# A change to a kernel

A Trainium2 kernel in Tile. Each change is traced through the code before it is run; then its result is given, and at the end why.

## The inputs

From the reference program:

~~~python
kernel_name = 'mk_hybrid_d1_jaxref_r4_6a0e86'
~~~

The reference program's inputs, by name, type and shape:

~~~text
L0_attn_a_x: float32 [4, 1024, 256]
L0_attn_a_w_qkv: float32 [768, 256]
L0_attn_a_w_gated: float32 [256, 256]
L0_attn_a_w_proj: float32 [256, 256]
L0_attn_a_gn_weight: float32 [256]
L0_attn_a_gn_bias: float32 [256]
L0_attn_b_time_maa_x: float32 [256]
L0_attn_b_time_maa_wkvrg: float32 [5, 256]
L0_attn_b_tm_w1: float32 [256, 160]
L0_attn_b_tm_w2: float32 [5, 32, 256]
L0_attn_b_time_decay: float32 [256]
L0_attn_b_td_w1: float32 [256, 64]
L0_attn_b_td_w2: float32 [64, 256]
L0_attn_b_time_faaaa: float32 [16, 16]
L0_attn_b_Wr: float32 [256, 256]
L0_attn_b_Wk: float32 [256, 256]
L0_attn_b_Wv: float32 [256, 256]
L0_attn_b_Wg: float32 [256, 256]
L0_attn_b_Wo: float32 [256, 256]
L0_attn_b_ln_w: float32 [256]
L0_attn_b_ln_b: float32 [256]
L0_ffn_Wg: float32 [8, 256]
L0_ffn_bg: float32 [8]
L0_ffn_w1: float32 [8, 512, 256]
L0_ffn_w2: float32 [8, 256, 256]
~~~

## The kernel

This version passes the check below. Parts that the changes do not touch are left out, as marked.

~~~python
from contextlib import ExitStack
import numpy as np
import concourse.bass as bass
import concourse.tile as tile
from concourse import mybir
from concourse.ap import dram_disjoint_views
from concourse._compat import with_exitstack
F32 = mybir.dt.float32
I32 = mybir.dt.int32
AF = mybir.ActivationFunctionType
ALU = mybir.AluOpType
AX = mybir.AxisListType
P = 128
B, T, C = 4, 1024, 256
KC = C // P
BLK = 512
NB = T // BLK
NT = BLK // P
H, D = 16, 16
GH = P // D
E = 8
DFF = 512
EPS = 1e-5
NEG = -3.0e38
GRP = 4
NBLK = B * NB
TT = NBLK * NT
NSL = 2 * TT + E - 1
HB = NBLK // 2
HT = HB * NT
FULL = 2 * HT - E + 1
W = C + 4
N_OUT = 2 * TT * P
O_ID = 0
O_KEY = O_ID + P
O_TRI = O_KEY + E
# ... lines 37 to 43 stand in the diff
O_CAUSAL = 0
O_GAMMA = O_CAUSAL + P
O_PAR = O_GAMMA + KC * P
N_RET = O_PAR + 2
N_AVG = P
O_SEL = 0
O_SUM = O_SEL + 4 * 32
N_CORE = O_SUM + P
O_CEN = 0
O_VAR = O_CEN + P
O_REP = O_VAR + KC * 32
N_TAIL = O_REP + KC * P
A_RET = N_KEEP
A_AVG = A_RET + N_RET
A_CORE = A_AVG + N_AVG
A_TAIL = A_CORE + N_CORE
A_PICK = A_TAIL + N_TAIL
N_CONST = A_PICK + 4 * P
V_GNW, V_GNB, V_MAAX, V_MAA, V_DECAY, V_U, V_LNW, V_LNB = 0, 1, 2, 3, 8, 9, 10, 11
N_VEC = 12
@with_exitstack
def hybrid_kernel(
    ctx: ExitStack,
    tc: tile.TileContext,
    x: bass.AP,
    rope: bass.AP,
    consts: bass.AP,
    vecs: bass.AP,
    w_qkv: bass.AP,
    w_gated: bass.AP,
# ... lines 74 to 88 left out
):
    nc = tc.nc
    mm = nc.tensor.matmul
    F = bass.MemoryType.PSUM
    def pool(name, side="left"):
        return tc.alloc_tile_pool(name=name, bufs=1, side=side, reuse_waits="tile")
    def banks(name):
        return tc.alloc_tile_pool(name=name, bufs=1, space=F, reuse_waits="tile")
    keep = pool("keep")
    small = tc.alloc_tile_pool(name="small", bufs=4)
    ps = banks("ps")
    def psum(shape, name, tag="mm"):
        t = ps.tile([P, 512], F32, name=name, tag=tag, bufs=3 if tag == "mm" else 1)
        n = int(np.prod(shape[1:]))
        if len(shape) == 2:
            return t[:, :n]
        return t[:, :n].rearrange("p (a b) -> p a b", b=shape[2])
    cst = keep.tile([P, N_KEEP], F32, name="cst")
    nc.sync.dma_start(out=cst, in_=consts[:, 0:N_KEEP])
    res = {}
    def load_x(b):
        for k in range(NB):
            r = keep.tile([P, NT, C], F32, name=f"res{b}_{k}", tag=f"res{b}_{k}")
            nc.sync.dma_start(
                out=r, in_=x[b, k * BLK : (k + 1) * BLK, :].rearrange("(i p) c -> p i c", p=P)
            )
            res[b * NB + k] = r
    load_x(0)
    vec = keep.tile([P, KC, N_VEC], F32, name="vec")
    nc.sync.dma_start(out=vec, in_=vecs.rearrange("p (k n) -> p k n", k=KC))
    ident = cst[:, O_ID : O_ID + P]
    key = cst[:, O_KEY : O_KEY + E]
# ... lines 121 to 127 stand in the diff
    mhalf = keep.tile([P, NT], F32, name="mhalf")
    nc.gpsimd.memset(mhalf, -0.5)
    eps = keep.tile([P, 1], F32, name="eps")
    nc.gpsimd.memset(eps, EPS)
    def weight(src, name, where):
        n = src.shape[1]
        t = where.tile([P, KC, n], F32, name=name)
        nc.sync.dma_start(out=t, in_=src.rearrange("(k p) n -> p k n", p=P))
        return t
    def inv_sqrt(o, var, n, name, scale=1.0):
        t = small.tile([P, n], F32, name=name, tag=f"var{n}", bufs=2)
        nc.gpsimd.tensor_scalar(t, var, scale, EPS, ALU.mult, ALU.add)
        nc.gpsimd.tensor_tensor(o, t, mhalf[:, :n], ALU.pow)
    def stats_of(r, rstd, shift, who):
        mv = small.tile([P, NT, 2], F32, name=f"{who}mv", tag="mv")
        for i in range(NT):
            st = small.tile([P, 6], F32, name=f"{who}st", tag="st")
            nc.vector.bn_stats(st, r[:, i, :])
            nc.vector.bn_aggr(mv[:, i, :], st)
        inv_sqrt(rstd, mv[:, :, 1], NT, f"{who}ve")
        nc.gpsimd.tensor_scalar(shift, mv[:, :, 0], -1.0, None, ALU.mult)
        nc.gpsimd.tensor_tensor(shift, shift, rstd, ALU.mult)
    def across(xn, n, out, who):
        tp = psum([P, 2 * KC, P], f"{who}xtp").rearrange("p (i k) t -> p i k t", k=KC)
        for i in range(2):
            for k in range(KC):
                nc.tensor.transpose(tp[:, i, k, :], xn(2 * n + i)[:, k * P : (k + 1) * P], ident)
        nc.scalar.copy(out.rearrange("p k (i t) -> p i k t", i=2), tp)
    def project_part(zT, w, i, who):
        op = psum([P, 2, C], f"{who}op")
# ... lines 158 to 164 left out
    def retention(pt, pa, wide, wqkv, wgate, wproj):
        CH = T // P
# ... lines 167 to 171 left out
        slots = []
        for n in range(3):
            t = pa.tile([P, H, 2 * D], F32, name=f"a_vz{n}")
            nc.gpsimd.memset(t, 0.0)
            slots.append(t)
        def normed(bk):
            r = res[bk]
            rstd = small.tile([P, NT], F32, name="a_rstd", tag="rstd")
            shift = small.tile([P, NT], F32, name="a_shift", tag="shift")
            stats_of(r, rstd, shift, "a_")
            xn = pa.tile([P, NT, C], F32, name="a_xn", tag="a_xn", bufs=1)
            for i in range(NT):
                nc.vector.tensor_scalar(
                    xn[:, i, :], r[:, i, :], rstd[:, i : i + 1], shift[:, i : i + 1],
# ... lines 186 to 200 left out
        def table(i):
# ... lines 202 to 253 left out
        def results(i):
# ... lines 255 to 287 left out
        def spread_in(b):
            st = small.tile([P, KC, NB, 6], F32, name="a_stats", tag="a_stats", bufs=2)
            mv = small.tile([P, KC, 2], F32, name="a_gmv", tag="a_gmv", bufs=2)
            for g in range(KC):
                for k in range(NB):
# ... lines 293 to 307 left out
        def scale_of(b):
# ... lines 309 to 313 left out
            rstd = small.tile([P, KC], F32, name="a_rs", tag="a_rs", bufs=2)
            inv_sqrt(rstd, var, KC, "a_gve")
            scale = small.tile([P, KC], F32, name="a_scale", tag="a_scale", bufs=2)
            nc.vector.tensor_mul(scale, rstd, vec[:, :, V_GNW])
            shift = small.tile([P, KC], F32, name="a_shift", tag="a_shift", bufs=2)
            nc.vector.tensor_mul(shift, mean, scale)
            nc.vector.tensor_sub(shift, vec[:, :, V_GNB], shift)
            for k in range(NB):
                bk = b * NB + k
                for g in range(KC):
                    yn = pt.tile([P, BLK], F32, name="a_yn", tag="a_yn", bufs=2)
                    nc.scalar.activation(
                        yn, yT[b][:, g, k * BLK : (k + 1) * BLK], AF.Identity,
                        scale=scale[:, g : g + 1], bias=shift[:, g : g + 1],
                    )
                    nc.gpsimd.tensor_mul(gT[bk][:, g, :], yn, gT[bk][:, g, :])
        def plan(step, f, *a):
            fill[max(step, 0)].append((f, a))
        for bk in range(1, NBLK):
            for n in range(2):
                plan(bk * NT - 4 + n, turned, bk, n)
        for bk in range(NBLK):
            for m in range(KC):
                plan(bk * NT + 1 + m, gate, bk, m)
        for b in range(B):
            end = (b + 1) * CH
            plan(end, mean_of, b)
            plan(end + 1, scale_of, b)
            for k in range(NB):
                for i in range(0, NT, 2):
                    plan(end + 3 + k * NT // 2 + i // 2, lambda bk, i: add_part(
                        project_part(gT[bk], wproj, i, "a_"), res[bk], i), b * NB + k, i)
        def begin():
            table(0)
            table(1)
# ... lines 349 to 354 left out
            turn(0)
        def rest(i):
            for f, a in fill[i]:
                f(*a)
        def step(i):
            if i + 2 < N:
                table(i + 2)
            scores(i)
            if i + 1 < N:
                turn(i + 1)
            if i + 2 < N:
                products(i + 2)
            rest(i)
            if i % NT == 0 and i // NT + 2 < NBLK:
                normed(i // NT + 2)
            results(i)
            if i % CH == CH - 1:
                spread_in(i // CH)
        return begin, step, rest
    class Piece:
        def __init__(self, moe, start, blocks, prev=None):
            self.moe, self.start, self.prev = moe, start, prev
            self.apart = prev is None and moe.layer == 1
            self.nt = blocks * NT
        def sm(self, shape, name, dt=F32, bufs=1):
            t = ph.tile([P, int(np.prod(shape))], dt, name=name, tag=name, bufs=bufs)
            shape = [self.nt if n == HT else n for n in shape]
            t = t[:, : int(np.prod(shape))]
            return t if len(shape) == 1 else t.rearrange("p (a b) -> p a b", b=shape[1])
        def block(self, n):
            if n == 0:
                self.logit = self.sm([HT, E], "m_logit")
                self.rstd = self.sm([HT], "m_rstd", bufs=2)
                self.shift = self.sm([HT], "m_shift", bufs=2)
            cols = slice(n * NT, (n + 1) * NT)
            stats_of(res[self.start + n], self.rstd[:, cols], self.shift[:, cols], "m_")
        def normed(self, xn, i):
            nc.scalar.activation(
                xn, res[self.start + i // NT][:, i % NT, :], AF.Identity,
                scale=self.rstd[:, i : i + 1], bias=self.shift[:, i : i + 1],
            )
        def tokens(self, n):
            xn = self.xn = [ph.tile([P, C], F32, name="m_xn", tag="m_xn", bufs=4) for i in range(NT)]
            for i in range(NT):
                self.normed(xn[i], n * NT + i)
        def turned(self):
            tT = self.tT = ph.tile([P, KC, BLK], F32, name="m_tT", tag="m_tT", bufs=1)
            for m in range(2):
                across(lambda i: self.xn[i], m, tT[:, :, 2 * m * P : (2 * m + 2) * P], "m_")
        def logits(self, n):
            self.tokens(n)
            self.turned()
            self.product()
        def product(self):
            tT = self.tT
            lp = self.lp = psum([P, NT, E], "m_lp")
            for i in range(NT):
                for c in range(KC):
                    mm(lp[:, i, :], lhsT=tT[:, c, i * P : (i + 1) * P], rhs=wr[:, c, :],
                       start=(c == 0), stop=(c == KC - 1))
        def biased(self, n):
            nc.vector.tensor_add(
                self.logit[:, n * NT : (n + 1) * NT, :], self.lp,
                bias.unsqueeze(1).to_broadcast([P, NT, E]),
            )
        def route(self):
# ... lines 421 to 426 left out
        def tmp(self, shape, name):
            if not self.apart:
                return self.sm(shape, name)
            n = int(np.prod(shape))
# ... lines 431 to 433 left out
        def routing(self):
            sm, tmp, logit, nt = self.sm, self.tmp, self.logit, self.nt
            def wide(t):
                return t.unsqueeze(2).to_broadcast([P, nt, E])
            def per(t, n=nt):
                return t.unsqueeze(1).to_broadcast([P, n, E])
            def each(t, n=nt):
                return t.unsqueeze(2).to_broadcast([P, E, n])
            if self.apart:
                self.bank("m_choice")
            tops, hots, wheres = [], [], []
            cur = logit
            eq = tmp([HT, E], "m_eq")
            for n in range(2):
                top = (tmp, sm)[n]([HT], f"m_top{n}")
                nc.vector.tensor_reduce(top, cur, AX.X, ALU.max)
                nc.vector.tensor_tensor(eq, cur, wide(top), ALU.is_equal)
                nc.vector.tensor_mul(eq, eq, per(key))
                where = sm([HT], f"m_where{n}")
                nc.vector.tensor_reduce(where, eq, AX.X, ALU.max)
                hot = (tmp, sm)[n]([HT, E], f"m_hot{n}")
                nc.vector.tensor_tensor(hot, eq, wide(where), ALU.is_equal)
                if n == 0:
                    cur = tmp([HT, E], "m_rest")
                    nc.vector.scalar_tensor_tensor(cur, hot, NEG, logit, ALU.mult, ALU.add)
                tops.append(top)
                wheres.append(where)
                hots.append(hot)
                if n == 0:
                    yield
            both = sm([HT, E], "m_both")
            nc.vector.tensor_add(both, hots[0], hots[1])
            dif = tmp([HT], "m_dif")
            nc.vector.tensor_sub(dif, tops[1], tops[0])
            tag = self.tag = sm([HT, 4], "m_tag", bufs=2)
            nc.vector.tensor_scalar(
                tag[:, :, 3], wheres[0], -1.0, float(E), ALU.mult, ALU.add)
            ex = sm([HT], "m_ex")
            nc.scalar.activation(ex, dif, AF.Exp)
            if self.apart:
                hot = sm([HT, E], "m_hot0")
                nc.scalar.copy(hot, hots[0])
                hots[0] = hot
            yield
            both = both.rearrange("p i e -> p e i")
            rp = psum([P, 512], "m_rank")
            self.room, self.col = rp, 2 * nt * E
            rank, cnt = (rp[:, n * nt * E : (n + 1) * nt * E].rearrange(
                "p (e i) -> p e i", e=E) for n in range(2))
            mm(rank, lhsT=before, rhs=both, start=True, stop=True)
            mm(cnt, lhsT=every, rhs=both, start=True, stop=True)
            nc.vector.tensor_copy(tag[:, :, 2], dest[:, self.start * NT : self.start * NT + nt])
            yield
            if self.apart:
                each_cnt = sm([E, HT], "m_cnt")
                nc.scalar.copy(each_cnt, cnt)
            else:
                each_cnt = cnt
            run = tmp([E, HT], "m_run")
            nc.vector.tensor_tensor_scan(
                run.rearrange("p e i -> p (e i)"), chains[nt], cnt.rearrange("p e i -> p (e i)"),
                0.0, ALU.mult, ALU.add,
            )
            den = tmp([HT], "m_den")
            nc.vector.tensor_scalar_add(den, ex, 1.0)
            nc.vector.reciprocal(tag[:, :, 0], den)
            nc.vector.scalar_tensor_tensor(
                tag[:, :, 1], den, -2.0, tag[:, :, 0], ALU.add, ALU.mult)
            def pages(t, total, n, op=ALU.is_gt, first=0):
                more = (ph if n == HT else px).tile([P, E, n], F32, name="m_more", tag=f"m_more{n}")
                nc.vector.tensor_tensor(
                    more, each(total, n), steps[:, first : first + n].unsqueeze(1).to_broadcast(
# ... lines 506 to 508 left out
            def firsts(name, count, start):
                behind = sm([E], f"{name}_behind")
                nc.vector.tensor_tensor_scan(behind, every[:, 0:E], count, start, ALU.mult, ALU.add)
                t = sm([E], name)
                nc.vector.tensor_sub(t, behind, count)
                return t, behind[:, E - 1 : E]
            def begins(name, first, cap):
                t = sm([E], name)
                nc.vector.scalar_tensor_tensor(t, first, float(P), cap, ALU.mult, ALU.subtract)
                return t
            prev, last = self.prev, run[:, :, nt - 1]
            part, rise, low = tmp([E], "m_part"), tmp([E], "m_rise"), tmp([E], "m_low")
            cap = sm([E], "m_cap")
            if prev is None:
                self.order = 0
                full = pages(tmp([E], "m_whole"), last, HT, ALU.is_ge, 1)
                self.pages = pages(sm([E], "m_pages0"), last, HT)
# ... lines 526 to 532 left out
                self.counts = sm([E], "m_counts0")
# ... lines 534 to 537 left out
            else:
                k = self.order = prev.order + 1
                self.counts = sm([E], f"m_counts{k}")
                nc.vector.tensor_add(self.counts, prev.counts, last)
                self.pages = pages(sm([E], f"m_pages{k}"), self.counts, TT)
                nc.vector.tensor_sub(part, self.pages, prev.pages)
                f, self.used = firsts(f"m_first{k + 1}", part, prev.used)
                self.segments = prev.segments + [f]
                nc.vector.tensor_scalar_mul(cap, prev.pages, float(P))
                high = begins("m_high", f, cap)
                nc.vector.tensor_sub(rise, high, prev.open)
                nc.vector.tensor_add(cap, cap, prev.open)
                nc.vector.tensor_add(low, prev.open, prev.counts)
                self.open = sm([E], f"m_open{k}")
                nc.vector.scalar_tensor_tensor(
                    self.open, part, 0.0, rise, ALU.is_gt, ALU.mult)
                nc.vector.tensor_add(self.open, self.open, prev.open)
            if not self.apart:
                yield
            off = sm([E, HT], "m_off")
            nc.vector.tensor_sub(off, run, each_cnt)
            nc.vector.tensor_add(off, off, each(low))
            slot = cnt if self.apart else sm([E, HT], "m_eq")
            nc.vector.tensor_add(slot, rank, off)
            new = sm([E, HT], "m_rest")
            nc.vector.tensor_tensor(new, slot, each(cap), ALU.is_ge)
            nc.vector.tensor_mul(new, new, each(rise))
            nc.vector.tensor_add(slot, slot, new)
            if not self.apart:
                yield
            self.at = []
            for n in range(2):
                t = sm([HT, E], "m_rest")
                nc.vector.tensor_mul(t, hots[n], slot.rearrange("p e i -> p i e"))
                f = tmp([HT], f"m_atf{n}")
                nc.vector.tensor_reduce(f, t, AX.X, ALU.add)
                a = sm([HT], f"m_at{n}", I32, bufs=2)
                nc.vector.tensor_copy(a, f)
                self.at.append(a)
        def table(self, k):
            moe = self.moe
            lo, n = (0, FULL) if self.prev is None else (FULL, NSL - FULL)
            where = ph if lo == 0 else px
            at = number[:, lo : lo + n]
            if k == 0:
                moe.expert_of = where.tile([P, n], F32, name="m_of", tag=f"m_of{lo}")
            of, f = moe.expert_of, self.segments[k]
            reach = where.tile([P, n, E - 1], F32, name="m_reach", tag=f"m_reach{lo}")
            nc.vector.tensor_tensor(
                reach, at.unsqueeze(2).to_broadcast([P, n, E - 1]),
                f[:, 1:E].unsqueeze(1).to_broadcast([P, n, E - 1]), ALU.is_ge)
            if k == 0:
                nc.vector.tensor_reduce(of, reach, AX.X, ALU.add)
            else:
                more = px.tile([P, n], F32, name="m_ofs", tag="m_ofs")
                nc.vector.tensor_reduce(more, reach, AX.X, ALU.add)
                nc.vector.tensor_add(of, of, more)
                nc.vector.tensor_scalar(more, at, f[:, 0:1], -float(E - 1), ALU.is_ge, ALU.mult)
                nc.vector.tensor_add(of, of, more)
            if k == 0 and lo == 0 or self.start + self.nt // NT == NBLK and k == self.order + 1:
                ofi = where.tile([P, n], I32, name="m_ofi", tag=f"m_ofi{lo}")
                nc.vector.tensor_copy(ofi, of)
                for j in range(n):
                    moe.ofi[lo + j] = ofi[0:1, j : j + 1]
                moe.ofs.append((lo, of))
        def send(self, i):
            row = ph.tile([P, W], F32, name="m_row", tag="m_row", bufs=6)
            self.normed(row[:, 0:C], i)
            nc.scalar.copy(row[:, C:W], self.tag[:, i, :])
            for n in range(2):
                nc.gpsimd.indirect_dma_start(
                    out=self.moe.sends[2 * (self.start * NT + i) + n][:, :],
                    out_offset=bass.IndirectOffsetOnAxis(ap=self.at[n][:, i : i + 1], axis=0),
# ... lines 611 to 617 stand in the diff
            self.slots = tc.dram_tile([NSL * P, W], F32, name=f"xg_all{layer}")
# ... lines 619 to 627 stand in the diff
            self.group = {lo + i: (g, i) for g, (lo, n) in enumerate(self.groups) for i in range(n)}
        def get(self, g):
            lo, n = self.groups[g]
            src = self.early if g > 1 and lo < FULL else self.slots
            t = self.xg[g] = px.tile([P, GRP, W], F32, name="m_xg", tag="m_xg", bufs=2)
            nc.sync.dma_start(
                out=t[:, 0:n, :],
                in_=src[lo * P : (lo + n) * P, :].rearrange("(j p) c -> p j c", p=P),
            )
        def fetch(self, j):
            g, i = self.group[j]
            if i == 0:
                self.get(g)
            tp = px2.tile([P, KC, P], F32, name="m_xtp", tag="m_xtp", bufs=2)
            for c in range(KC):
                nc.tensor.transpose(tp[:, c, :], self.xg[g][:, i, c * P : (c + 1) * P], ident)
            self.xt[j] = px.tile([P, KC, P], F32, name="m_xt", tag="m_xt", bufs=2)
            nc.scalar.copy(self.xt[j], tp)
        def up(self, j):
            hp = psum([P, DFF], "m_hp")
            for c in range(KC):
                mm(hp, lhsT=self.xt[j][:, c, :],
                   rhs=w1a[:, bass.ds(self.ev[j], 1), c, :].rearrange("p o n -> p (o n)"),
                   start=(c == 0), stop=(c == KC - 1))
            sg = px.tile([P, C], F32, name="m_sg", tag="m_sg", bufs=2)
            nc.scalar.activation(sg, hp[:, 0:C], AF.Silu)
            self.act[j] = px.tile([P, C], F32, name="m_a", tag="m_a", bufs=2)
            nc.vector.tensor_mul(self.act[j], hp[:, C : 2 * C], sg)
            g, i = self.group[j]
            if i == 0:
                n = self.groups[g][1]
                tags = self.xg[g][:, 0:n, C:W]
                lo, of = self.ofs[0 if j < FULL else 1]
                second = px.tile([P, GRP], F32, name="m_second", tag="m_second", bufs=2)[:, 0:n]
                p = self.share[g] = px.tile([P, GRP], F32, name="m_share", tag="m_share", bufs=2)
                to = self.to[g] = px.tile([P, GRP], I32, name="m_to", tag="m_to", bufs=2)
                nc.vector.tensor_tensor(
                    second, tags[:, :, 3], of[:, j - lo : j - lo + n], ALU.not_equal)
                nc.vector.tensor_mul(p[:, 0:n], tags[:, :, 1], second)
                nc.vector.tensor_add(p[:, 0:n], p[:, 0:n], tags[:, :, 0])
                nc.vector.scalar_tensor_tensor(
                    second, second, float(TT * P), tags[:, :, 2], ALU.mult, ALU.add)
# ... lines 670 to 681 left out
            for c in range(KC):
                mm(op, lhsT=self.aT[j][:, c, :],
                   rhs=w2a[:, bass.ds(self.ev[j], 1), c, :].rearrange("p o n -> p (o n)"),
                   start=(c == 0), stop=(c == KC - 1))
            g, i = self.group[j]
            y = px.tile([P, C], F32, name="m_y", tag="m_y", bufs=4)
            nc.scalar.activation(y, op, AF.Copy, scale=self.share[g][:, i : i + 1])
            nc.gpsimd.indirect_dma_start(
                out=self.scatters[j][:, :],
                out_offset=bass.IndirectOffsetOnAxis(ap=self.to[g][:, i : i + 1], axis=0),
                in_=y, in_offset=None,
            )
        def expert(self, j):
            self.ev[j] = nc.tensor.value_load(self.ofi[j], min_val=0, max_val=E - 1)
        def tiles(self, extra):
            self.fetch(0)
            self.expert(0)
            for j in range(NSL + 2):
                if j + 1 < NSL:
                    self.fetch(j + 1)
                if j < NSL:
                    self.up(j)
                if j + 1 < NSL:
                    self.expert(j + 1)
                if 0 <= j - 1 < NSL:
                    self.turn(j - 1)
                if j > 1:
                    self.down(j - 2)
                for f, *a in extra.get(j, ()):
                    f(*a)
# ... lines 712 to 718 stand in the diff
            )
        def take(self, i):
            bk = i // NT
            r = res[bk][:, i % NT, :]
            for n in range(2):
                nc.vector.tensor_add(r, self.rows[i][:, n, :], r)
            self.done(bk, i % NT)
        def join(self, n):
            bk, c = divmod(n, 2)
            row = c * TT * P + bk * BLK
            nc.gpsimd.dma_start(
                out=res[bk],
                in_=self.results[row : row + BLK, :].rearrange("(i p) c -> p i c", p=P),
                accum_op=ALU.add,
            )
        def done(self, bk, i):
            if self.layer == 1 and i == NT - 1:
                b, k = divmod(bk, NB)
                nc.sync.dma_start(
                    out=out[b, k * BLK : (k + 1) * BLK, :].rearrange("(i p) c -> p i c", p=P),
                    in_=res[bk],
                )
    def rwkv(pi, w):
        st = [dict() for _ in range(NBLK)]
        vds = [[tc.dram_tile([P, 2 * BLK], F32, name=f"v_all{n}{g}") for g in range(KC)]
               for n in range(2)]
        def half(where, name, bufs=2):
            return where.tile([P, BLK], F32, name=name, tag=name, bufs=bufs)
        def full(where, name, bufs=2, n=BLK):
            return where.tile([P, KC, n], F32, name=name, tag=name, bufs=bufs)
        def stats(j):
            d = st[j]
            r = res[j]
            d["rstd"] = small.tile([P, NT], F32, name="w_rstd", tag="rstd")
            d["shift"] = small.tile([P, NT], F32, name="w_shift", tag="shift")
            stats_of(r, d["rstd"], d["shift"], "w_")
        def normed(j):
            d = st[j]
            r = res[j]
            if "rstd" not in d:
                stats(j)
            rstd, shift = d["rstd"], d["shift"]
            xn = d["xn"] = pi.tile([P, NT, C], F32, name="w_xn", tag="w_xn", bufs=1)
            for i in range(NT):
                nc.scalar.activation(xn[:, i, :], r[:, i, :], AF.Identity,
                                     scale=rstd[:, i : i + 1], bias=shift[:, i : i + 1])
            xT = d["xT"] = full(pi, "w_xT", n=BLK + 1)
            if j % NB == 0:
# ... lines 767 to 778 left out
        def mix(j, part):
            d = st[j]
            if part == 0:
                dst, lo, n = half(pi, "w_m0", 1), 0, P
            else:
                dst, lo, n = pi.tile([32, BLK], F32, name="w_m1", tag="w_m1", bufs=1), P, 32
            d["m", part] = dst
            mp = psum([P, BLK], "w_mp")
            for c in range(KC):
                mm(mp[:n, :], lhsT=w["tm_now"][:, c, lo : lo + n], rhs=d["now"][:, c, :],
                   start=(c == 0), stop=False)
            for c in range(KC):
                mm(mp[:n, :], lhsT=w["tm_old"][:, c, lo : lo + n], rhs=d["xT"][:, c, 0:BLK],
                   start=False, stop=(c == KC - 1))
            nc.scalar.activation(dst, mp[:n, :], AF.Tanh)
        def deltas(j, parts):
            d = st[j]
            dps = []
            def product(f, c):
# ... lines 798 to 801 left out
                dps.append((f, c, dp))
            def mixed():
                for f, c, dp in dps:
# ... lines 805 to 808 left out
                    if f in (0, 2) and j >= NBLK - 2:
# ... lines 810 to 893 left out
        def ready(j, n, h):
# ... lines 895 to 898 left out
            if j % NB == 0:
# ... lines 900 to 903 left out
        def run(j, n, h, between=()):
# ... lines 905 to 908 left out
            for q in range(2):
                nc.vector.tensor_tensor_scan(
                    s[:, q, 1 : BLK + 1], wk[:, 0, :], vb[:, q, :],
                    0.0 if j % NB == 0 else st[j - 1]["carry"][:, n, 2 * h + q : 2 * h + q + 1],
# ... lines 913 to 921 left out
        def carried(j, n):
            d = st[j]
            if j % NB < NB - 1:
# ... lines 925 to 963 left out
        def root(j):
# ... lines 965 to 968 left out
            for i in range(4):
                rows = slice(32 * i, 32 * i + 32)
                nc.vector.scalar_tensor_tensor(
                    w["rstd"][rows, i * P : (i + 1) * P], e[rows, :], 1.5, y[rows, :],
                    ALU.add, ALU.mult,
                )
        def spread_out(j, g):
            rp = st[j]["rp"] = psum([P, BLK], "w_rp")
            mm(rp, lhsT=w["rep"][:, g, :], rhs=w["rstd"], start=True, stop=True)
# ... lines 978 to 994 left out
        first = [
# ... lines 996 to 1024 left out
        late = {
# ... lines 1026 to 1054 left out
        def at(parts, j):
            return [(f, j + dj, *a) for dj, f, *a in parts if 0 <= j + dj < NBLK]
# ... lines 1057 to 1059 left out
        def prepare(n):
            do(first[n] if n >= 0 else [(0, stats)], 0)
        def step(j, n, middle, front):
            def filled(m):
                if j + m // 16 < NBLK:
                    fill(j + m // 16, m % 16)
            def mixing(h):
                if (n, h) in given and j + 1 < NBLK:
# ... lines 1068 to 1080 left out
            if following[0] < NBLK:
                for h in range(2):
                    ready(*following, h)
            do(late[n], j)
# ... lines 1085 to 1090 left out
        def finish(n):
            if n == 0:
                sums(NBLK - 1, 7)
            else:
                do(rest[n - 1], NBLK - 1)
        return prepare, step, finish
    def rwkv_inputs(pi):
# ... lines 1098 to 1111 left out
        for n, src in (("v", w_v), ("g", w_g)):
            t = pi.tile([P, KC, C], F32, name=f"w_{n}")
            flat = pi.tile([P, KC, C], F32, name=f"w_{n}0", tag="w_xf", bufs=4)
            nc.sync.dma_start(out=flat, in_=src.rearrange("(k p) n -> p k n", p=P))
# ... lines 1116 to 1124 left out
    def rwkv_rest(w):
# ... lines 1126 to 1129 left out
        after = pct.tile([P, N_TAIL], F32, name="tail_c")
# ... lines 1131 to 1138 left out
        w["ln"] = ln = pct.tile([P, KC, N_VEC], F32, name="w_ln")
        w["lnw"], w["lnb"] = ln[:, :, V_LNW : V_LNW + 1], ln[:, :, V_LNB : V_LNB + 1]
        w["rstd"] = pct.tile([P, BLK], F32, name="w_rstd")
        nc.gpsimd.memset(w["rstd"], 0.0)
        total = w["sum"]
        w["sum"] = pcs.tile([P, KC, P], F32, name="w_sum")
        for g in range(KC):
            nc.vector.tensor_scalar_mul(w["sum"][:, g, :], total, vec[:, g, V_U : V_U + 1])
    def rwkv_last(w, q):
        if q == 0:
            nc.sync.dma_start(out=w["after"], in_=consts[:, A_TAIL:A_PICK])
        for i in range(4):
            rows = slice(32 * q + GH * i, 32 * q + GH * (i + 1))
            nc.sync.dma_start(
                out=w["o"][rows, :, :],
                in_=w_o.rearrange("(g h n) c -> n h g c", g=KC, n=D)[4 * i + q],
            )
            nc.sync.dma_start(
                out=w["ln"][rows, :, :],
                in_=vecs.rearrange("(h n) (k m) -> n h k m", n=D, k=KC)[4 * i + q],
            )
    wr = weight(router, "wr", keep)
    bias = keep.tile([P, E], F32, name="bias")
    nc.sync.dma_start(out=bias, in_=router_b.partition_broadcast(P))
    ph = pool("ph")
    def room(where):
        return (where.tile([P, E, KC, DFF], F32, name="w1a"),
                where.tile([P, E, KC, C], F32, name="w2a"))
    def load(t, src, experts=range(E), eng=nc.sync):
        for e in experts:
# ... lines 1169 to 1175 stand in the diff
    ret_c = prm.tile([P, N_RET], F32, name="ret_c")
    nc.sync.dma_start(out=ret_c, in_=consts[:, A_RET:A_AVG])
    wqkv = weight(w_qkv, "wqkv", prm)
    wgate = weight(w_gated, "wgate", prm)
    avg = prt.tile([P, P], F32, name="avg")
    nc.sync.dma_start(out=avg, in_=consts[:, A_AVG:A_CORE])
    wproj = weight(w_proj, "wproj", prt)
    causal = ret_c[:, O_CAUSAL : O_CAUSAL + P]
    gamma = ret_c[:, O_GAMMA : O_GAMMA + KC * P].rearrange("p (g c) -> p g c", g=KC)
    even = ret_c[:, O_PAR : O_PAR + 1]
    odd = ret_c[:, O_PAR + 1 : O_PAR + 2]
    zero = prm.tile([P, W], F32, name="zero")
    nc.gpsimd.memset(zero, 0.0)
    blanks = [(t, lo, min(GRP, NSL - lo)) for t in moes for lo in range(0, NSL, GRP)]
    def clear(n):
        t, lo, k = blanks[n]
        nc.sync.dma_start(
            out=t.slots[lo * P : (lo + k) * P, :].rearrange("(j p) c -> p j c", p=P),
            in_=zero.unsqueeze(1).to_broadcast([P, k, W]),
        )
    begin, step, rest = retention(prt, prm, wide, wqkv, wgate, wproj)
    begin()
    for b in range(1, B):
        load_x(b)
    CHUNKS = B * T // P
    PARTS = 6
    m, mid = moes[0].pieces[:2]
    for i in range(CHUNKS):
        step(i)
        if i == 4:
# ... lines 1206 to 1210 left out
        if i in (13, 15, 20, 22):
            m.block((13, 15, 20, 22).index(i))
        if i in (14, 16, 21, 23):
            m.logits((14, 16, 21, 23).index(i))
            m.biased((14, 16, 21, 23).index(i))
        if i in (23, 24):
            for _ in range((2, 4)[i - 23]):
                m.route()
        if i == 26:
            m.table(0)
        if i >= 25:
            for t in range(3 * (i - 25), min(3 * (i - 24), HT)):
                m.send(t)
        if i in (28, 30):
            mid.block((i - 28) // 2)
        if i == 29:
            mid.logits(0)
            mid.biased(0)
        if i == 31:
            mid.tokens(1)
    prm.release()
    wide.release()
    des = tc.manual_schedule(engines={mybir.EngineType.DVE, mybir.EngineType.Pool})
    des.__enter__()
    pw1b = pool("pw1b", "right")
    w2a = pw1b.tile([P, E, KC, C], F32, name="w2a")
    load(w2a, w2)
    px = pool("px", "right")
    px2 = banks("px2")
# ... lines 1240 to 1263 stand in the diff
        made["w"] = rwkv_inputs(pi)
        made["rwkv"] = rwkv(pi, made["w"])
    moe = moes[0]
    mid, end = moe.pieces[1:]
    add(0, mid.turned)
    add(0, mid.product)
    add(0, mid.biased, 1)
    for n in range(7):
        add(n, rest, CHUNKS + n)
    add(5, end.block, 0)
# ... lines 1274 to 1282 stand in the diff
    pi, w = made["pi"], made["w"]
    prepare, wstep, finish = made["rwkv"]
    px2.release()
    px.release()
    pw1b.release()
    pw1.release()
    pct, pcs, pwk = pool("pct", "right"), pool("pcs", "right"), banks("pwk")
    queue = tc.manual_schedule(engines={mybir.EngineType.SP})
    queue.__enter__()
    rwkv_rest(w)
# ... lines 1293 to 1299 stand in the diff
        add(3 * i + 1, back.join, 2 * HB + i)
    for i in range(HT):
        add(SENT[i], next_a.send, i)
    for n in range(2 * HB - 1):
        m = [p for p in moe.pieces if p.start <= n][-1]
        add(8 * n + 15, m.block, n - m.start)
        add(8 * n + 16, m.tokens, n - m.start)
        fronts[8 * n + 18] = [(m.turned,)]
        add(8 * n + 19, m.product)
        mids[8 * n + 20] = [(m.biased, n - m.start)]
    for n in (44, 44, 45, 46):
        add(n, next_a.route)
    add(62, next_a.table, 0)
    for n in (61, 62, 63):
        add(n, mid.route)
    for j in range(NBLK):
        for n in range(8):
            wstep(j, n, mids.get(8 * j + n, []), fronts.get(8 * j + n, []))
            if j == 0 and 1 <= n <= 4:
                rwkv_last(w, n - 1)
            for f, *a in extra.get(8 * j + n, ()):
                f(*a)
            if j == NBLK - 1 and n == 1:
                pi.release()
                pw2 = pool("pw2")
                w1a, w2a = room(pw2)
            if j == NBLK - 1 and n > 1:
                for t, src in ((w1a, w1), (w2a, w2)):
                    load(t, src, range((n - 2) * E // 6, (n - 1) * E // 6), nc.scalar)
    finish(0)
    queue.__exit__(None, None, None)
    pwk.release()
    pcs.release()
# ... lines 1333 to 1354 stand in the diff
        p.release()
def rope_tables():
    f = np.float32
    half = np.arange(0, D, 2, dtype=f)
    inv = (f(1.0) / f(10000.0) ** (half / f(D))).astype(f)
    t = np.arange(T, dtype=f)
    freq = np.repeat(t[:, None] * inv[None, :], 2, axis=-1).astype(f)
    sv = ((half + f(0.4 * D)) / f(1.4 * D)).astype(f)
    scale = np.repeat(sv[None, :] ** ((t - T // 2) / f(512.0))[:, None], 2, axis=-1)
    freq, scale = freq.astype(np.float64), scale.astype(np.float64)
    gamma = (f(1.0) - f(2.0) ** (f(-5.0) - np.arange(H, dtype=f))).astype(np.float64)
    pos = np.arange(T) % P
    up = gamma[None, :] ** pos[:, None]
    sign = np.where(np.arange(D) % 2 == 0, -1.0, 1.0)
    out = np.empty((T, 2, 2, H, D), np.float64)
    for j, (s, g) in enumerate(((scale * D**-0.5, up), (1.0 / scale, 1.0 / up))):
        out[:, 0, j] = (np.cos(freq) * s)[:, None, :] * g[:, :, None]
        out[:, 1, j] = (np.sin(freq) * s * sign)[:, None, :] * g[:, :, None]
    out = out.reshape(T // P, P, 2 * 2 * C).transpose(1, 0, 2)
    return np.ascontiguousarray(out.reshape(P, -1).astype(f))
def constants():
    c = np.zeros((P, N_CONST), np.float32)
    i = np.arange(P)
    block = i[:, None] // D == i[None, :] // D
    c[:, O_ID : O_ID + P] = np.eye(P)
    c[:, O_KEY : O_KEY + E] = np.arange(E, 0, -1)
# ... lines 1381 to 1388 stand in the diff
    m = c[:, A_RET:]
    m[:, O_CAUSAL : O_CAUSAL + P] = i[:, None] <= i[None, :]
    for g in range(KC):
        gamma = 1.0 - 2.0 ** (-5.0 - (GH * g + i // D))
        m[:, O_GAMMA + g * P : O_GAMMA + (g + 1) * P] = block * (gamma**P)[:, None]
    m[:, O_PAR] = (i // D) % 2 == 0
    m[:, O_PAR + 1] = (i // D) % 2 == 1
    c[:, A_AVG : A_AVG + P] = block / D
    m = c[:, A_CORE:]
    head = i % GH
    r = np.arange(32)
    for j in range(4):
        c[:, A_PICK + j * P : A_PICK + (j + 1) * P] = (
            (i // GH % 4 == j)[:, None] & (head[:, None] == i[None, :] // D))
        m[:, O_SEL + j * 32 : O_SEL + (j + 1) * 32] = (
            (i[:, None] // D == r[None, :] % GH) & (r[None, :] // GH == j))
    m[:, O_SUM : O_SUM + P] = i[:, None] // D == head[None, :]
    m = c[:, A_TAIL:]
    same = head[:, None] == head[None, :]
    m[:, O_CEN : O_CEN + P] = np.eye(P) - same / D
    for g in range(KC):
        m[:, O_VAR + g * 32 : O_VAR + (g + 1) * 32] = (
            (head + GH * g)[:, None] == np.arange(32)[None, :]) / D
        m[:, O_REP + g * P : O_REP + (g + 1) * P] = (i % 32)[:, None] == (head + GH * g)[None, :]
    return c
def kernel(**inputs):
    import concourse.bacc as bacc
    from concourse.bass_utils import run_bass_kernel_spmd
    g = {k: np.asarray(v) for k, v in inputs.items()}
# ... lines 1418 to 1420 left out
    vecs = np.stack(rows).reshape(N_VEC, KC, P).transpose(2, 1, 0).reshape(P, KC * N_VEC)
# ... lines 1422 to 1445 left out
    for name, v in given.items():
        v = np.ascontiguousarray(v)
# ... lines 1448 to 1455 left out
    return r.results[0]["out_0"]
~~~

## The check

Each version is built for the chip and then run in the instruction-level simulator with its race detector on. The run must end, and the outputs must be finite and agree with the reference within bounds. A version can fail by a data race, a semaphore race, a deadlock, NaN or inf, wrong values, a read of memory that it has not written, or a refusal by the build. The simulator fills memory that was never written with NaN and refuses most reads of bytes that still belong to an earlier tile. Tile gives a tile its slot at its first write; tiles of one tag take their slots in the order in which the code first writes them, while other ready work may be reordered; a deadlock over slots is found when the kernel is built.

## Change 1, to the kernel above

~~~diff
--- before.py
+++ after.py
@@ -37,7 +37,7 @@
 O_ALL = O_TRI + P
 O_STEP = O_ALL + P
 O_CHAIN = O_STEP + TT
-O_NUM = O_CHAIN + HT * E + NB * NT * E
+O_NUM = O_CHAIN + (HT + NB * NT + NT) * E
 O_DEST = O_NUM + NSL
 O_PAD = O_DEST + TT
 N_KEEP = O_PAD + NSL
@@ -121,7 +121,10 @@
     before = cst[:, O_TRI : O_TRI + P]
     every = cst[:, O_ALL : O_ALL + P]
     steps = cst[:, O_STEP : O_STEP + TT]
-    chains = {HT: cst[:, O_CHAIN : O_CHAIN + HT * E], NB * NT: cst[:, O_CHAIN + HT * E : O_NUM]}
+    chains, lo = {}, O_CHAIN
+    for n in (HT, NB * NT, NT):
+        chains[n] = cst[:, lo : lo + n * E]
+        lo += n * E
     number = cst[:, O_NUM : O_NUM + NSL]
     dest = cst[:, O_DEST : O_DEST + TT]
     void = cst[:, O_PAD : O_PAD + NSL]
@@ -611,7 +614,7 @@
                     in_=row, in_offset=None,
                 )
     class Moe:
-        def __init__(self, layer):
+        def __init__(self, layer, pieces):
             self.layer = layer
             self.xg, self.to, self.ev, self.xt, self.act, self.aT = {}, {}, {}, {}, {}, {}
             self.rows, self.share, self.ofi, self.ofs = {}, {}, {}, []
@@ -619,9 +622,10 @@
             *self.sends, self.early = dram_disjoint_views(self.slots, 2 * TT + 1)
             self.results = tc.dram_tile([N_OUT + NSL * P, C], F32, name=f"y_all{layer}")
             *self.scatters, self.back = dram_disjoint_views(self.results, NSL + 1)
-            self.pieces = [Piece(self, 0, HB)]
-            for n in range(HB, NBLK, NB):
-                self.pieces.append(Piece(self, n, NB, self.pieces[-1]))
+            self.pieces, n = [], 0
+            for k in pieces:
+                self.pieces.append(Piece(self, n, k, self.pieces[-1] if n else None))
+                n += k
             self.groups = [(0, 1)] + [
                 (lo, min(GRP, end - lo)) for start, end in ((1, FULL), (FULL, NSL))
                 for lo in range(start, end, GRP)]
@@ -712,7 +716,8 @@
         def ask(self, i, where=None):
             y = self.rows[i] = (where or px).tile(
                 [P, 2, C], F32, name="m_back", tag="m_back", bufs=8 if where else 3)
-            src = self.back if 2 <= i < HT else self.results
+            first = [i - NT * p.start for p in self.pieces if i >= NT * p.start][-1]
+            src = self.back if first >= 2 and i < TT - NT else self.results
             nc.sync.dma_start(
                 out=y,
                 in_=src[0:N_OUT, :].rearrange("(n i p) c -> i p n c", n=2, p=P)[i],
@@ -1169,7 +1174,7 @@
             eng.dma_start(out=t[:, e, :, :], in_=src[e].rearrange("(k p) n -> p k n", p=P))
     ctx.enter_context(
         tc.manual_schedule(engines={mybir.EngineType.PE, mybir.EngineType.Activation}))
-    moes = [Moe(n) for n in range(2)]
+    moes = [Moe(0, (HB, NB, NB)), Moe(1, (HB, NB, 1, 1))]
     pw1 = pool("pw1", "right")
     prt, prm = pool("prt"), pool("prm")
     wide = banks("wide")
@@ -1240,24 +1245,21 @@
     extra, made = {}, {}
     def add(j, f, *a):
         extra.setdefault(j, []).append((f, *a))
-    def pieces_sent(mid, end, logits):
-        for i in range(mid.nt):
-            add(4 + i, mid.send, i)
-        for n, j in logits:
-            add(j, end.logits, n)
-            add(j, end.biased, n)
-        for n in range(PARTS):
-            add((9, 9, 10, 11, 11, 11)[n], end.route)
-        for i in range(end.nt):
-            add(12 + i, end.send, i)
-        add(6, mid.table, 0)
-        add(7, mid.table, 1)
-        add(14, mid.table, 2)
-        add(18, end.table, 3)
-    def back_to(moe):
-        for i in range(HT):
-            add(FULL + 16 + i, moe.ask, i)
-            add(FULL + 18 + i, moe.take, i)
+    def pieces_sent(moe):
+        j = 4
+        for p in moe.pieces[1:]:
+            for i in range(p.nt):
+                add(j + i, p.send, i)
+            j += p.nt
+        for k, j in enumerate((6, 7, 14, 18, 20)[: len(moe.pieces) + 1]):
+            add(j, moe.pieces[max(k - 1, 1)].table, k)
+    def back_to(moe, pieces):
+        for p in pieces:
+            lo, hi = p.start * NT, p.start * NT + p.nt
+            start = 2 * hi + E - 1 + 2
+            for i in range(lo, hi):
+                add(start + i - lo, moe.ask, i)
+                add(start + 2 + i - lo, moe.take, i)
     def inputs():
         prt.release()
         pi = made["pi"] = pool("pi")
@@ -1274,9 +1276,14 @@
     add(7, end.block, 1)
     for j in (1, 1, 2, 2, 3, 3):
         add(j, mid.route)
-    pieces_sent(mid, end, ((0, 7), (1, 9)))
+    for n, j in ((0, 7), (1, 9)):
+        add(j, end.logits, n)
+        add(j, end.biased, n)
+    for j in (9, 9, 10, 11, 11, 11):
+        add(j, end.route)
+    pieces_sent(moe)
     add(FULL + 4, inputs)
-    back_to(moe)
+    back_to(moe, moe.pieces[:1])
     for n in range(-1, 8):
         add(FULL + 23 + 3 * n if n >= 0 else FULL + 22, lambda n: made["rwkv"][0](n), n)
     moe.tiles(extra)
@@ -1293,7 +1300,7 @@
     prepare(8)
     prepare(9)
     back, moe = moes
-    next_a, mid, end = moe.pieces
+    next_a, mid, late, end = moe.pieces
     extra, mids, fronts = {}, {}, {}
     SENT = (47, 48, 50, 52, 54, 55, 56, 57, 57, 58, 58, 59, 59, 60, 60, 61)
     for i in range(2 * HB):
@@ -1333,22 +1340,28 @@
     px = pool("px", "right")
     px2 = banks("px2")
     extra = {}
-    add(0, end.logits, 0)
-    add(0, end.biased, 0)
+    add(0, late.logits, 0)
+    add(0, late.biased, 0)
     for j, n in ((0, 1), (1, 2), (3, 3), (4, 4), (5, 5), (6, 6), (6, 7)):
         add(j, finish, n)
-    add(6, end.block, 1)
+    add(6, end.block, 0)
     for n, j in enumerate((1, 2, 3)):
         add(j, mid.route)
-    pieces_sent(mid, end, ((1, 8),))
-    back_to(moe)
+    for j in (4, 4, 5, 6, 6, 7):
+        add(j, late.route)
+    add(8, end.logits, 0)
+    add(8, end.biased, 0)
+    for j in (9, 9, 10, 11, 11, 12):
+        add(j, end.route)
+    pieces_sent(moe)
+    back_to(moe, moe.pieces[:3])
     moe.tiles(extra)
     px2.release()
     px.release()
     pe = pool("pe", "right")
-    for i in range(HT, TT):
+    for i in range(TT - NT, TT):
         moe.ask(i, pe)
-    for i in range(HT, TT):
+    for i in range(TT - NT, TT):
         moe.take(i)
     des.__exit__(None, None, None)
     for p in (pe, pct, pw2, ph, ps, small, keep):
@@ -1381,8 +1394,10 @@
     c[:, O_TRI : O_TRI + P] = i[:, None] < i[None, :]
     c[:, O_ALL : O_ALL + P] = 1.0
     c[:, O_STEP : O_STEP + TT] = P * np.arange(TT)
-    c[:, O_CHAIN : O_CHAIN + HT * E] = np.arange(HT * E) % HT > 0
-    c[:, O_CHAIN + HT * E : O_NUM] = np.arange(NB * NT * E) % (NB * NT) > 0
+    lo = O_CHAIN
+    for n in (HT, NB * NT, NT):
+        c[:, lo : lo + n * E] = np.arange(n * E) % n > 0
+        lo += n * E
     c[:, O_NUM : O_NUM + NSL] = np.arange(NSL)
     c[:, O_DEST : O_DEST + TT] = P * np.arange(TT) + i[:, None]
     c[:, O_PAD : O_PAD + NSL] = N_OUT + P * np.arange(NSL) + i[:, None]
~~~

### Trace

1. The hunks in order. Constants in use: NB=2, NT=4, NBLK=8, TT=32, NSL=71, HB=4, HT=16, FULL=25.
 - `O_NUM` grows by NT*E = 32 columns, so `cst` grows by 128 bytes per partition.
 - `chains` becomes a loop over n = 16, 8, 4.
 - `Moe.__init__` takes `pieces`, the block counts.
 - `ask` picks its DRAM view from the piece start and from `i < TT - NT`.
 - `moes`: layer 0 gets (4,2,2), layer 1 gets (4,2,1,1).
 - `pieces_sent` and `back_to` are rewritten over lists of pieces. They touch SBUF tags `m_row`, `m_tag`, `m_at`, `m_rstd`, `m_shift`, `m_back`.
 - The layer 0 caller is spelled out; layer 1 unpacks `next_a, mid, late, end`.
 - The last phase adds `late.logits`, `late.route`, `end.block(0)`, `end.logits(0)`, and asks for the final NT rows in `pe`.
 - `constants()` writes the chain columns by the same loop.

2. Do the chain columns match? The device slices start at O_CHAIN with lengths 128, 64 and 32. The host writes `np.arange(n * E) % n > 0` over the same lengths, 224 columns in all, and `O_NUM` is O_CHAIN + (16+8+4)*8. They agree, and `chains[nt]` now has key 4. O_DEST, O_PAD and N_KEEP derive from it.

3. Layer 0 pieces: starts 0, 4, 6, with `None` for the first since n is 0. This is the old list. In `pieces_sent`, mid sends at 4..11 and end at 12..19, as before. `(6,7,14,18,20)[:4]` gives mid.table 0, 1, 2 and end.table 3. For `back_to(moe.pieces[:1])`, hi=16 and start = 32+7+2 = 41 = FULL+16, takes at 43 onward. Nothing moved.

4. Layer 1 pieces: starts 0, 4, 6, 7; nt 16, 8, 4, 4; orders 0, 1, 2, 3. Tables: k=3 is late.table(3) at 18, k=4 is end.table(4) at 20. `k == self.order + 1` with 7+1 == NBLK holds only for end at k=4, so the integer table is built once, before `expert(25)` at trip 24. Segment counts grow by one per piece, so index 4 exists for end. This part is sound.

5. Are rows asked for before their results exist? For late, hi=28 and start = 56+9 = 65; tokens below tile 28 can fill slots 0..62, and `down(62)` runs in trip 64. For mid, start = 57, slots to 54, `down(54)` in trip 56. The last take is at trip 70, inside range(73). In `ask`, the first two rows of each piece use `results` and the rest `back`; the last NT use `results`. What `dram_disjoint_views` tracks is not printed, so only the counting closes here.

6. Is `late` prepared? In the rwkv phase n runs 0..6. For n=6, `[p ... if p.start <= n][-1]` is late, and `add(8 * n + 15, m.block, ...)` puts late.block(0) at step 63, which runs. Its tokens land at 64, which never runs, and `late.logits(0)` at trip 0 supplies them. mid gets block 0 at 47 and block 1 at 55. Six `late.route` calls match six generator parts (five yields and the end). The fourth part, with px tiles, falls in trip 5, after `px` exists.

7. Which slots do the pieces hold? `self.rstd = self.sm([HT], "m_rstd", bufs=2)` and the same for `m_shift`: two slots each in `ph`, shared by all pieces. Formerly only mid and end overlapped after next_a. Now there are three. mid's rstd is written at 47 and 55, and read by `self.normed(row[:, 0:C], i)` in its sends at trips 4..11. late's is written at 63 and read at trip 0 and in sends at trips 12..15. At trip 6, `end.block(0)` first writes a third. Is any slot free? next_a's is finished: its last send is at step 61. But mid and late fill both slots.

8. So `end`'s first write at trip 6 must await release of mid's tile, which depends on its last reader, the send of i=7 at trip 11 (late's is later still). The rstd write is `nc.gpsimd.tensor_tensor(o, t, ...)` on Pool. Pool and DVE are under `des`, PE and Activation under the outer `manual_schedule`, so their order is the code's order.

9. Can the ScalarE readers run ahead of the blocked Pool write? Row buffering alone would allow it: rows 0 and 1 are scattered in trips 4 and 5, and six `m_row` slots could take rows 2 to 7 without another scatter. The block is elsewhere. `add(8, end.logits, 0)` stands before `pieces_sent(moe)`, so in trip 8 the ScalarE queue first holds `end.tokens`, whose `normed` reads `end.rstd`. ScalarE's queue is strict FIFO, so mid's sends of i=4..7 (trips 8..11) come behind it.

10. The cycle: `end.rstd` write (Pool, trip 6) waits for the release of mid's rstd; that waits for mid's `normed` in trips 8..11 (ScalarE); those stand behind `end.tokens` in trip 8; that waits for the `end.rstd` write. Could late's slot release instead? Its readers are at 12..15, behind the same instruction. The cycle stands for `m_shift` too.

11. Remaining places. `m_tag` also has two slots: mid's is read until trip 11, late's is written at trip 4 and read until 15, and end's is first written by DVE in trip 9, so the same pressure exists there. `m_at0` is gentler: end's is written by its last route part in trip 12, after mid's last scatter is issued in 11. `m_logit` (one slot) is next written by `biased` in trip 8, after late read it in trip 4.

12. Weighing: the numbers, tables and row timing hold, but three pieces need two-slot statistics at once, with the release behind a consumer of the third. This is fixed by ordered queues, so it does not depend on a schedule, and it should surface when slots are assigned at build, before any data fault could be seen. The forecast is a deadlock over `m_rstd`/`m_shift` in layer 1.

Verdict before the run: it deadlocks (chance of passing: 4 in 100).

### Result

The version deadlocked.

~~~text
DeadlockException: Deadlock detected!
Tile m_xg_11908 (needed by I-11909, InstDMACopy from kernel.py::637) is waiting for a slot of tag 'm_xg' (without tag= or offset=, a tile's tag is its name) of pool 'px' (bufs=2); all of that tag's slots are held by m_xg_11420, m_xg_11705.
Tile m_rstd_11286 (needed by I-11303, InstTensorTensor from kernel.py::143) is waiting for a slot of tag 'm_rstd' (without tag= or offset=, a tile's tag is its name) of pool 'ph' (bufs=2); all of that tag's slots are held by m_rstd_10799, m_rstd_9890.
If the tiles on a line above must be live at the same time, raise bufs= for their tag or give some of them another tag.
  line 1468, in kernel: with tile.TileContext(nc) as tc:
~~~

## Trying a fix

Steps 7 to 10 found it: `m_rstd_11286`, first written by I-11303, is `end`'s; `m_rstd_10799` and `m_rstd_9890` are the two held slots of `ph`. `m_tag` in step 11 would lock likewise, so all of `end`'s preparation must follow `mid`'s last send, without extra SBUF.

~~~diff
--- before.py
+++ after.py
@@ -1345,12 +1345,12 @@
     for j, n in ((0, 1), (1, 2), (3, 3), (4, 4), (5, 5), (6, 6), (6, 7)):
         add(j, finish, n)
-    add(6, end.block, 0)
+    add(12, end.block, 0)
     for n, j in enumerate((1, 2, 3)):
         add(j, mid.route)
     for j in (4, 4, 5, 6, 6, 7):
         add(j, late.route)
-    add(8, end.logits, 0)
-    add(8, end.biased, 0)
-    for j in (9, 9, 10, 11, 11, 12):
+    add(12, end.logits, 0)
+    add(12, end.biased, 0)
+    for j in (12, 12, 13, 14, 14, 15):
         add(j, end.route)
     pieces_sent(moe)
~~~

`mid`'s last send is in trip 11, so the writes of `end`'s statistics and tag in trip 12 wait only for earlier instructions. The last route part in trip 15 still precedes `end`'s sends at 16 to 19 and `end.table(4)` at 20. No buffer is added. The rank bank spans trips 13 and 14, as `late`'s spans 5 and 6. The remaining risk is a DRAM ordering fault that the deadlock hid. Chance of passing: 79 in 100.

The patched version passed the check.

The run confirms that the patch cures the deadlock without another buffer and that no later fault stops this version; it was not run on a chip. It gives up the overlap of `end`'s preparation with `mid`'s sends in trips 6 to 11. "must follow" is too strong: a third slot per tag is another way, which the message names. The patch leaves `m_xg` as it was, so the message's `m_xg` line only followed from this lock. No run tested `m_tag` alone, and its cycle leans on left-out lines of `turn`.

## Why change 1 failed

A rotating tag needs a slot for each piece between first write and last read, unless the reads that free one can run before the next piece's first write: none of them may stand, in an ordered queue, behind an instruction that waits for that write. The rule comes from the code and the message. Before the change layer 1 had three pieces, and at most two needed statistics together: `next_a` and `mid`, then `mid` and `end`.

On a chip. The build stops while the instructions are being ordered, so no program exists and nothing reaches a chip.

The trace in hindsight. The forecast was right, by the right cause; steps 7 to 10 decided it.

Step 6 is false in "falls in trip 5". The calls stand at 4, 4, 5, 6, 6, 7, so the fourth part, which makes the px tiles, runs in trip 6. Nothing else depended on it. Step 3 is false in "Nothing moved": the trip numbers of layer 0 stay, but the adds of `end.logits`, `end.biased` and `end.route` now stand before `pieces_sent(moe)`, so in trips 7, 9, 10 and 11 they run ahead of `mid.send`, where the old code put them behind it. The patched version keeps that order in layer 0, so it did no harm there.

Step 4's claim that index 4 exists leans on left-out lines that set the first piece's segments.

Step 11 left `m_tag` as "the same pressure"; the patched version moves `end`'s first write of it to trip 12, behind `mid`'s last read. The pass also settles the space doubt, and the table and row timing as far as the check sees.

To carry over. When a sequence of pieces is split into more, count for each rotating tag how many pieces are between first write and last read at once. Then check, in the fixed engine order, whether the reader that frees a slot stands behind an instruction that waits, directly or through others, for the first write of the tile that needs the slot.
